# A change to a kernel

A Trainium2 kernel in raw Bass. Each change is traced through the code before it is run; then its result is given, and at the end why.

## The inputs

The reference program's inputs, by name, type and shape:

~~~text
x: float32 [32, 32, 512]
ctx_1024: float32 [32, 257, 512]
mask_1x1xSxS2_ik0: int32 [1, 1, 32, 257]
L0_xattn_Wq: float32 [512, 512]
L0_xattn_bq: float32 [512]
L0_xattn_Wk: float32 [512, 512]
L0_xattn_bk: float32 [512]
L0_xattn_Wv: float32 [512, 512]
L0_xattn_bv: float32 [512]
L0_xattn_Wo: float32 [512, 512]
L0_xattn_bo: float32 [512]
L0_attn_Wq: float32 [512, 512]
L0_attn_bq: float32 [512]
L0_attn_Wk: float32 [512, 512]
L0_attn_bk: float32 [512]
L0_attn_Wv: float32 [512, 512]
L0_attn_bv: float32 [512]
L0_ffn_W1: float32 [8, 512, 2048]
L0_ffn_W2: float32 [8, 2048, 512]
L0_ffn_Wg: float32 [512, 8]
L0_ffn_bg: float32 [8]
~~~

## The kernel

This version passes the check below. Parts that the changes do not touch are left out, as marked.

~~~python
from contextlib import ExitStack
from itertools import count
import concourse.bass as bass
from concourse import mybir
F32 = mybir.dt.float32
F16 = mybir.dt.float16
I32 = mybir.dt.int32
U32 = mybir.dt.uint32
ALU = mybir.AluOpType
ACT = mybir.ActivationFunctionType
AX_X = mybir.AxisListType.X
P = 128
B, S, D = 32, 32, 512
L = 257
H = 16
DK = D // H
KC = D // P
HC = P // DK
T = B * S
NT = T // P
PB = 2
STEPS = B // PB
LAST_ROWS = 4 * PB * (D // P)
LM = 256
PAIRS = PB * KC
P_BLOCKS = 2 * KC * LM // P + 1
E, FF = 8, 2048
# ... lines 28 to 32 left out
NF = D // 2
# ... lines 34 to 36 left out
SW = 2.0 ** 12
SK = 2.0 ** 6
SP_ = 2.0 ** 12
# ... lines 40 to 44 left out
ISD = 1.0 / (float(DK) ** 0.5)
def perceiver_block(nc, i, out):
    ctx = ExitStack()
    with ctx:
        def sem(name):
            return ctx.enter_context(nc.semaphore(name))
        KB = 1024
# ... lines 52 to 58 stand in the diff
        FIRST_BANKS = (BG, BH, BA, BB)
        def size(shape, dt):
            n = 2 if dt == F16 else 4
            for x in shape:
# ... lines 63 to 78 left out
            def take(self, shape, dt, parts=P):
                v = view(self.at, shape, dt, parts)
                self.at += -(-size(shape, dt) // 32) * 32
                assert self.at <= self.end, (self.at, self.end)
                return v
        keep = Region(0, 28 * KB)
# ... lines 85 to 89 left out
        mask_bias = keep.take([L], F32)
# ... lines 91 to 95 left out
        rstd = keep.take([NT], F32)
        score_sums = keep.take([PAIRS], F32)
        sums_scaled = keep.take([PAIRS], F32)
        recip = keep.take([PAIRS], F32)
# ... lines 100 to 106 stand in the diff
        perm = keep.take([NT, CAP], F16)
        slot_iota = keep.take([CAP], F32)
        tri16 = keep.take([P], F16)
        ones16 = keep.take([P], F16)
        wg_stage = keep.take([KC, E], F32)
        wg_hl = [keep.take([KC, E], F16) for _ in range(2)]
# ... lines 113 to 118 left out
        logits, is_max, score, slot_of = (keep.take([NT, E], F32) for _ in range(4))
        onehot16 = keep.take([NT, E], F16)
        top, top2 = (keep.take([NT], F32) for _ in range(2))
        most = keep.take([1], F32)
# ... lines 123 to 126 left out
        ab = [keep.take([2, 2, 4], F16) for _ in range(2)]
        xa = Region(28 * KB, 204 * KB)
        q_off = xa.at
        qT = [xa.take([KC, T], F16) for _ in range(2)]
        wk_off = xa.at
        wk = [xa.take([KC, D], F16) for _ in range(2)]
        wv = [xa.take([KC, D], F16) for _ in range(2)]
        wo_off = xa.at
        wo = [xa.take([KC, D], F16) for _ in range(2)]
        attT = [xa.take([KC, T], F16) for _ in range(2)]
        lnT = attT
        stage_off = xa.at
        ctx_stage = [xa.take([KC, PB * LM], F32) for _ in range(2)]
        ctx_hl = [[xa.take([KC, PB * LM], F16) for _ in range(2)] for _ in range(2)]
        wq = ctx_hl[1]
# ... lines 142 to 148 stand in the diff
        p_rows = [xa.take([P_BLOCKS * P], F16) for _ in range(PB)]
        p_hl = [[z[:, n * KC * LM:(n + 1) * KC * LM].rearrange("p (c x) -> p c x", c=KC) for z in p_rows] for n in range(2)]
        p_last = [z[:, 2 * KC * LM:2 * KC * LM + LAST_ROWS].rearrange("p (r n j) -> p r n j", r=2, n=2) for z in p_rows]
        pt_off = xa.at
        pT = [xa.take([P_BLOCKS, P], F16) for _ in range(PB)]
        p_last_f = xa.take([PAIRS], F32)
        vl_all = xa.take([STEPS, P], F16, parts=LAST_ROWS)
        vl_cur = xa.take([PAIRS, P], F16)
        att_st = [xa.take([KC, PB, S], F16) for _ in range(2)]
        klast = [xa.take([KC, B], F16) for _ in range(2)]
        ctxl_stage = xa.take([KC, B], F32)
        ctxl = [xa.take([KC, B], F16) for _ in range(2)]
        bk_col = xa.take([KC], F32)
        bv_col = xa.take([KC], F32)
        mask_int = view(sm_off, [L], I32)
        q_f = [view(pt_off + n * 2 * KB, [D], F32) for n in range(2)]
        bv_bc = [view(pt_off + 4 * KB + n * KB, [KC, P], F16) for n in range(2)]
        bo_bc = view(pt_off + 6 * KB, [D], F32)
        vlast = [view(sm_off + 2 * KB + n * KB, [D], F16, parts=B) for n in range(2)]
        bias_tile = view(sm_off + 4 * KB, [D], F32)
# ... lines 169 to 175 stand in the diff
        wt_a = [view(a, [2, D], F32) for a in a_at]
        wt_b = [view(a + W_HALF, [2, D], F32) for a in a_at]
        wt_sum = [view(a, [2, D], F32) for a in spare_at]
        wt = [[[view(base + n * W_HALF // 2, [2, D], F16) for n in range(2)] for base in (a_at[k], spare_at[k])]
              for k in range(3)]
        xhat0 = view(wt_off, [NT, D], F32)
# ... lines 182 to 185 left out
        fa = Region(stage_off, 204 * KB)
        dft_off = fa.at
        dft = [fa.take([2, 2, NF], F16) for _ in range(2)]
        idft = fa.take([KC, NF], F32)
        wf_off = fa.at
        wf = [[fa.take([KC, D], F16) for _ in range(2)] for _ in range(3)]
# ... lines 192 to 212 left out
        w_hl = [[view(at + n * PIECE // 2, [PW], F16) for n in range(2)] for at in piece_at]
# ... lines 214 to 219 left out
        hid_hl = [ea.take([FC, CAP], F16) for _ in range(2)]
        hid_f = [ea.take([2, CAP], F32) for _ in range(4)]
# ... lines 222 to 225 left out
        x2_rows = [ea.take([D], F32), ea.take([D], F32, parts=CB)]
        names = """x_landed0 x_landed1 x_landed2 ident_landed consts_landed wq_landed wk_landed wv_landed wo_landed ctxl_landed bias_landed
        ctx_landed0 ctx_landed1 dft_landed idft_landed wt_landed0 wt_landed1 wt_landed2 ab_landed out_landed
# ... lines 229 to 241 stand in the diff
            return lnT[n][:, :, t * P:(t + 1) * P]
        def ln1T_tile(n, t):
            return ln1T[t // HT][n][:, :, t % HT * P:(t % HT + 1) * P]
        def hl_passes(a, b):
            return ((a[0], b[0]), (a[0], b[1]), (a[1], b[0]))
        block = ctx.enter_context(nc.Block())
        @block.sync
        def _(sp):
# ... lines 250 to 254 left out
            for src, dst in ((i["ident16"], ident16), (i["bq"], bq_col), (i["bk"], bk_col),
                             (i["bv"], bv_col), (i["diag"], diag),
                             (i["own_head"], own_head)):
                sp.dma_start(dst, src).then_inc(s["consts_landed"], 16)
            for g in range(HC):
                sp.dma_start(mask_int[g * S:(g + 1) * S], i["mask"]).then_inc(s["consts_landed"], 16)
# ... lines 261 to 286 left out
            def p_transposed(m):
                for b in range(PB):
                    sp.wait_ge(s["p_lo"], m * 8 + (4 + 4 * b))
                    sp.wait_ge(s["p_last_ready"], m * 2 + (1 + b))
                    if m > 0:
                        sp.wait_ge(s["pv_ps"], m * 2 - 1 + b)
                    sp.dma_start_transpose(pT[b], p_rows[b]).then_inc(s[f"pt_landed{b}"], 16)
            def load_ctx(st, par):
                sp.wait_ge(s["split_lo"], st - 1)
                sp.dma_start(ctx_stage[par], i["ctx_t"][st]).then_inc(s[f"ctx_landed{par}"], 16)
            load_ctx(2, 0)
            for m in range(STEPS):
# ... lines 299 to 301 left out
                if m + 3 == STEPS:
                    sp.wait_ge(s["split_lo"], STEPS)
# ... lines 304 to 306 left out
            def load_piece(n, e, k):
                src = i["w1"] if k < 4 else i["w2"]
                at = piece_stage(n, k)
                sp.dma_start(e_stage[at], src[bass.ds(e * 4 + k % 4, 1)].rearrange("a p x -> p (a x)")
                             ).then_inc(s[f"e_landed{at}"], 16)
            sp.wait_ge(s["fold_ps"], 3 * KC)
            sp.wait_ge(s["pv_free"], STEPS * PB)
            for k in range(PIECES - 1):
                sp.wait_ge(s["e_lo"], from_zero(k - 3))
# ... lines 316 to 344 left out
        def _(pool):
# ... lines 346 to 354 left out
            g.memset(vl_cur, 0.0).then_inc(s["last_zero"], 1)
            for n in range(KC * 2):
                pool.wait_ge(s["q_f32"], n + 1)
                half, c = divmod(n, KC)
                g.tensor_copy(qT[0][:, c, half * D:(half + 1) * D], q_f[n % 2]).then_inc(s["q_hi"], 1)
# ... lines 360 to 362 left out
            for b in range(PB):
                g.memset(p_rows[b][:, 2 * KC * LM:], 0.0).then_inc(s["last_zero"], 1)
# ... lines 365 to 371 left out
            def last_keys(m, b):
                js = slice(b * KC, b * KC + KC)
                pool.wait_ge(s["recip_done"], m * 2 + (1 + b))
                pool.sem_inc(s["pool_waits"], 1)
                g.tensor_tensor(p_last_f[:, js], sm[:, js, LM], recip[:, js], ALU.mult).then_inc(s["last_f32"], 1)
                pool.wait_ge(s["last_f32"], m * 2 + (1 + b))
                pool.sem_inc(s["pool_waits"], 1)
                both = p_last_f[:, js].unsqueeze(1).broadcast_to((P, 2, KC))
                g.tensor_copy(p_last[b][:, :, 0, js], both).then_inc(s["last_f16"], 1)
                pool.wait_ge(s["last_f16"], m * 2 + (1 + b))
                pool.sem_inc(s["pool_waits"], 1)
                g.tensor_tensor(p_last[b][:, :, 1, js], both, p_last[b][:, :, 0, js], ALU.subtract
# ... lines 384 to 389 stand in the diff
                    g.tensor_tensor(vl_cur[0:LAST_ROWS],
# ... lines 391 to 408 stand in the diff
                    for n in range(2):
                        last = g.tensor_copy(attT[n][:, :, bass.ds(st * (PB * S) - PB * S, PB * S)],
                                             att_st[n].rearrange("p c b q -> p c (b q)"))
                    last.then_inc(s["att_copied"], 1)
                if cur and prev:
                    last_keys(st, 0)
            step(0, prev=False)
            pool.wait_ge(s["bias_done"], 1)
            pool.wait_ge(s["ln_out"], NT)
            g.tensor_tensor(x_tok, x_tok, bias_tile.unsqueeze(1).broadcast_to((P, NT, D)), ALU.add
                            ).then_inc(s["x_biased"], 1)
            last_keys(0, 0)
# ... lines 421 to 423 left out
            with pool.Fori(1, STEPS // 2 - 1) as k:
# ... lines 425 to 442 left out
            def scatter(n, e):
                pool.wait_ge(s["y_out"], n + 1)
                pool.sem_inc(s["pool_waits"], 1)
# ... lines 446 to 455 left out
            def expert(n, e):
                if e + 1 < E:
                    pool.wait_ge(s["xt_ps"], n)
                    pool.sem_inc(s["pool_waits"], 1)
# ... lines 460 to 468 left out
            def round_(r, first=False):
                pool.wait_ge(s["ids_done"], r + 1)
                pool.sem_inc(s["pool_waits"], 1)
# ... lines 472 to 477 left out
                pool.sem_inc(s["pool_waits"], 1)
# ... lines 479 to 485 left out
        def _(act):
            a = nc.scalar
            def hi(dst, src, scale):
                return a.activation(dst, src, ACT.Copy, scale=scale)
            def weight_hi(dst, src, landed):
                act.wait_ge(s[landed], 16)
                hi(dst[0], src, SW).then_inc(s["w_hi"], 1)
# ... lines 493 to 500 left out
            for n in range(KC * 2):
# ... lines 502 to 506 left out
                act.wait_ge(s["q_lo"], from_zero(n - 1))
                c = n % KC
                a.activation(q_f[n % 2], (BC, BD)[n % 2][:], ACT.Identity, bias=bq_scaled[:, c:c + 1],
                             scale=1.0 / SW).then_inc(s["q_f32"], 1)
                if n == 4:
                    act.wait_ge(s["ctxl_landed"], 16)
                    hi(ctxl[0], ctxl_stage, SX).then_inc(s["ctxl_split"], 1)
                    act.wait_ge(s["ab_split"], 1)
                    hi(ab[0], ab_sd, SW).then_inc(s["ab_split"], 1)
# ... lines 516 to 518 left out
                if n == 6:
                    act.wait_ge(s["ctx_landed0"], 16)
                    hi(ctx_hl[0][0], ctx_stage[0], SX).then_inc(s["split_hi"], 1)
            act.wait_ge(s["last_ps"], 1)
            hi(klast[0], BE[:, 0:KC * B].rearrange("p (c b) -> p c b", c=KC), SK / (SX * SW)).then_inc(s["last_hi"], 1)
            act.wait_ge(s["last_ps"], 2)
            hi(vlast[0], BF[0:B, :], 1.0 / SW).then_inc(s["last_hi"], 1)
            def mixing_weights_hi(k, n):
# ... lines 527 to 529 left out
                hi(wt[k][n][0], (wt_sum[k], wt_b[k])[n], SW).then_inc(s["wt_hi"], 1)
            def fold_hi(n):
                act.wait_ge(s["fold_ps"], n + 1)
                hi(wf[n // KC][0][:, n % KC, :], FOLD_BANKS[n % 4][:], SF / (SW * SW)).then_inc(s["fold_hi"], 1)
            def step(st, par, landed, cur=True, prev=True, nxt=True, mixing=None):
                n0 = st * 8
# ... lines 536 to 542 stand in the diff
                        fold_hi(2 * c + 1)
# ... lines 544 to 550 stand in the diff
                    act.wait_ge(s["s_neg"], m * 2 + 1 + b)
                    for j in range(b * KC, b * KC + KC):
                        a.activation(sm[:, j, :], sm[:, j, :], ACT.Exp, bias=neg_max[:, j:j + 1],
                                     scale=ISD / (SX * SK), accum_out=score_sums[:, j:j + 1]
                                     ).then_inc(s["exp_done"], 1)
                def p_hi(m, b):
# ... lines 557 to 575 stand in the diff
                    hi(ctx_hl[1 - par][0], ctx_stage[1 - par], SX).then_inc(s["split_hi"], 1)
                k_hi(2)
                k_hi(3)
                if mixing is not None:
# ... lines 580 to 597 stand in the diff
            with act.Fori(1, STEPS // 2 - 1) as k:
                step(k * 2, 0, k * 16 + 16)
                step(k * 2 + 1, 1, k * 16 + 32)
            step(STEPS - 2, 0, STEPS // 2 * 16, mixing=1)
            step(STEPS - 1, 1, 0, nxt=False, mixing=2)
            step(STEPS, 0, 0, cur=False, nxt=False)
            act.wait_ge(s["abias_ps"], 1)
            hi(dft_bias, BG[:, 0:KC * 4].rearrange("p (c m) -> p c m", c=KC), 1.0 / (SW * SW)).then_inc(s["abias_done"], 1)
            def piece_hi(n, k):
                at = piece_stage(n, k)
                act.wait_ge(s[f"e_landed{at}"], piece_landed(n, k))
                hi(w_hl[k][0], e_stage[at], SG if k < 4 else S2).then_inc(s["e_hi"], 1)
            tokens_hi(ln1T_tile, NT, 0)
            act.wait_ge(s["abias_done"], 1)
            def l2_split(t):
# ... lines 613 to 616 left out
                hi(l2_tile(0, t), l2_f[:, t, :], 1.0).then_inc(s["l2_hi"], 1)
# ... lines 618 to 621 left out
            for n, (m, c, half) in enumerate(SPEC_ORDER):
# ... lines 623 to 629 left out
                if n == 18:
                    act.wait_ge(s["gate_landed"], 16 * 8)
                    hi(wg_hl[0], wg_stage, SG).then_inc(s["wg_split"], 1)
# ... lines 633 to 652 left out
            def expert(n, prev=True, nxt=True):
                for k in range(FC // 2):
                    act.wait_ge(s["h_ps"], n * 8 + k + 1)
                    act.wait_ge(s["h_lo"], from_zero(n * 8 + k - 3))
# ... lines 657 to 659 left out
                    hi(hid_hl[0][:, 2 * k:2 * k + 2, :], hid_f[k % 4], SH).then_inc(s["h_hi"], 1)
# ... lines 661 to 666 left out
                for c in range(KC):
# ... lines 668 to 670 left out
                    hi(yT[:, c, :], (BC, BD)[c % 2][:, 0:CAP], 1.0 / (S2 * SH)).then_inc(s["y_done"], 1)
# ... lines 672 to 686 left out
        def _(dve):
            v = nc.vector
            chain = count(1)
            def lo(dst, src, scale, h):
                return v.scalar_tensor_tensor(dst, src, scale, h, ALU.mult, ALU.subtract)
            def variances(ts, scale=1.0):
# ... lines 693 to 696 left out
                v.tensor_scalar(var_eps[:, ts[0]:ts[-1] + 1], mean_var[:, ts[0]:ts[-1] + 1, 1], EPS, scale, ALU.add,
                                ALU.mult).then_inc(s["ln_var"], 1)
            def normalise(n, dst):
                dve.wait_ge(s["ln_rstd"], n + 1)
                for t in LN_GROUPS[n]:
                    v.tensor_scalar(dst[:, t, :], x_tok[:, t, :], mean_var[:, t, 0:1], rstd[:, t:t + 1],
                                    ALU.subtract, ALU.mult).then_inc(s["ln_out"], 1)
# ... lines 704 to 708 left out
            def weight_lo(n, w, src):
                dve.wait_ge(s["w_hi"], n + 1)
                lo(w[1], src, SW, w[0]).then_inc(s["w_lo"], 1)
# ... lines 712 to 721 left out
            dve.wait_ge(s["consts_landed"], 16 * (6 + HC))
            v.tensor_scalar(bq_scaled, bq_col, SX, None, ALU.mult).then_inc(s["bq_done"], 1)
# ... lines 724 to 728 left out
            v.tensor_scalar(k_bias[0], bk_all, SK, None, ALU.mult).then_inc(s["chain_dve"], 1)
# ... lines 730 to 732 left out
            def query_lo(n):
                half, c = divmod(n, KC)
                cols = slice(half * D, (half + 1) * D)
                dve.wait_ge(s["q_hi"], n + 1)
                v.tensor_tensor(qT[1][:, c, cols], q_f[n % 2], qT[0][:, c, cols], ALU.subtract).then_inc(s["q_lo"], 1)
# ... lines 738 to 743 left out
            v.tensor_scalar(bv_bc[0], bv_all, SW, None, ALU.mult).then_inc(s["chain_dve"], 1)
# ... lines 745 to 752 left out
            lo(ctxl[1], ctxl_stage, SX, ctxl[0]).then_inc(s["ctxl_split"], 1)
            dve.wait_ge(s["ab_split"], 2)
            lo(ab[1], ab_sd, SW, ab[0]).then_inc(s["ab_split"], 1)
# ... lines 756 to 760 left out
            lo(ctx_hl[0][1], ctx_stage[0], SX, ctx_hl[0][0]).then_inc(s["split_lo"], 1)
# ... lines 762 to 766 left out
            lo(vlast[1], BF[0:B, :], 1.0 / SW, vlast[0]).then_inc(s["last_lo"], 1)
            dve.wait_ge(s["bias_landed"], 16)
            dve.wait_ge(s["bias_ps"], 1)
            v.scalar_tensor_tensor(bias_tile, BG[:], 1.0 / (SW * SW), bo_bc, ALU.mult, ALU.add
                                   ).then_inc(s["bias_done"], 1)
            def mixing_weights_lo(k, n):
                dve.wait_ge(s["wt_hi"], 2 * k + n + 1)
                lo(wt[k][n][1], (wt_sum[k], wt_b[k])[n], SW, wt[k][n][0]).then_inc(s["wt_lo"], 1)
            def fold_lo(n):
                dve.wait_ge(s["fold_hi"], n + 1)
                lo(wf[n // KC][1][:, n % KC, :], FOLD_BANKS[n % 4][:], SF / (SW * SW), wf[n // KC][0][:, n % KC, :]
                   ).then_inc(s["fold_free"], 1)
            def step(st, par, cur=True, prev=True, nxt=True, mixing=None):
                n0 = st * 8
# ... lines 781 to 787 stand in the diff
                        fold_lo(2 * c + 1)
# ... lines 789 to 800 stand in the diff
                def maxima(b):
                    js = slice(b * KC, b * KC + KC)
                    dve.wait_ge(s["s_free"], n0 + 4 + 4 * b)
                    v.reduce_max(row_max[:, js], sm[:, js, :], AX_X).then_inc(s["s_max"], 1)
                    dve.wait_ge(s["s_max"], st * 2 + 1 + b)
                    v.tensor_scalar(neg_max[:, js], row_max[:, js], -ISD / (SX * SK), None, ALU.mult
                                    ).then_inc(s["s_neg"], 1)
                def reciprocals(m, b):
                    js = slice(b * KC, b * KC + KC)
                    dve.wait_ge(s["exp_done"], m * 8 + 4 + 4 * b)
                    v.tensor_scalar(sums_scaled[:, js], score_sums[:, js], 1.0 / SP_, None, ALU.mult
                                    ).then_inc(s["sums_sc"], 1)
                    dve.wait_ge(s["sums_sc"], m * 2 + 1 + b)
                    v.reciprocal(recip[:, js], sums_scaled[:, js]).then_inc(s["recip_done"], 1)
                def p_lo(m, b):
                    for j in range(b * KC, b * KC + KC):
                        dve.wait_ge(s["p_hi"], m * 8 + 1 + j)
# ... lines 818 to 833 stand in the diff
                k_lo(1)
                k_lo(2)
                if nxt:
                    dve.wait_ge(s["split_hi"], st + 2)
                    lo(ctx_hl[1 - par][1], ctx_stage[1 - par], SX, ctx_hl[1 - par][0]).then_inc(s["split_lo"], 1)
                k_lo(3)
# ... lines 840 to 849 stand in the diff
                    if prev:
                        dve.wait_ge(s["last_f32"], st * 2)
# ... lines 852 to 875 stand in the diff
                step(k * 2, 0)
                step(k * 2 + 1, 1)
            step(STEPS - 2, 0, mixing=1)
            step(STEPS - 1, 1, nxt=False, mixing=2)
            step(STEPS, 0, cur=False, nxt=False)
            def x1(t):
                dve.wait_ge(s["wo_ps"], t + 1)
                v.scalar_tensor_tensor(x_tok[:, t, :], (BE, BF, BA, BB)[t % 4][:], 1.0 / (SX * SW), x_tok[:, t, :],
                                       ALU.mult, ALU.add).then_inc(s["x1_done"], 1)
# ... lines 885 to 901 left out
            def piece_lo(n, k):
                dve.wait_ge(s["e_hi"], n * 8 + k + 1)
                lo(w_hl[k][1], e_stage[piece_stage(n, k)], SG if k < 4 else S2, w_hl[k][0]).then_inc(s["e_lo"], 1)
            rr, ii, ri, ir = (bind_sums[:, n] for n in range(4))
            a1, a2, b2 = (lhs_bind[:, n] for n in range(3))
            def bind(half, parity):
# ... lines 908 to 912 left out
                v.tensor_tensor(prod, k_, v_, ALU.mult).then_inc(s["products"], 1)
# ... lines 914 to 917 left out
                v.tensor_tensor(prod[:, 1], k_[:, 1], v_[:, 0], ALU.mult).then_inc(s["products"], 1)
# ... lines 919 to 921 left out
                at = (slice(None), parity, bs)
# ... lines 923 to 925 left out
                if parity == 0:
                    last.then_inc(s["chain_dve"], 1)
                    dve.wait_ge(s["chain_dve"], next(chain))
                    at = (slice(0, 1), 0, bs)
# ... lines 930 to 951 left out
            def x2(t):
                bank = (BA, BB, BE, BF)[t % 4]
                even, odd = bank[:, 0:NF], bank[:, NF:D]
# ... lines 955 to 960 left out
                v.tensor_tensor(both[:, 1], both[:, 1], odd, ALU.subtract).then_inc(s["x2_done"], 1)
# ... lines 962 to 982 left out
            lo(wg_hl[1], wg_stage, SG, wg_hl[0]).then_inc(s["wg_split"], 1)
# ... lines 984 to 986 left out
            for n, (t, u) in ((5, LN_GROUPS[5]), (6, LN_GROUPS[6])):
# ... lines 988 to 991 left out
                if n == 5:
                    dve.wait_ge(s["ln_rstd"], n + 1)
                    v.scalar_tensor_tensor(shift[:, t:u + 1], mean_var[:, t:u + 1, 0], -1.0, rstd[:, t:u + 1],
                                           ALU.mult, ALU.mult).then_inc(s["l2_shift"], 1)
# ... lines 996 to 1005 left out
            v.scalar_tensor_tensor(
                logits, BC[:, 0:NT * E].rearrange("p (t e) -> p t e", e=E), 1.0 / (SX * SG), by_tile(bg_bc),
                ALU.mult, ALU.add).then_inc(s["chain_dve"], 1)
# ... lines 1009 to 1013 left out
            v.tensor_tensor(score, is_max, by_tile(rank_order), ALU.mult).then_inc(s["chain_dve"], 1)
# ... lines 1015 to 1019 left out
            v.tensor_tensor(own_ids, onehot16.unsqueeze(3).broadcast_to((P, NT, E, 2)),
                            tok_ids.unsqueeze(2).broadcast_to((P, NT, E, 2)), ALU.mult).then_inc(s["own_done"], 1)
            dve.wait_ge(s["rank_ps"], 1)
            v.scalar_tensor_tensor(slot_of, BD[:, 0:NT * E].rearrange("p (t e) -> p t e", e=E), 1.0, onehot16,
                                   ALU.add, ALU.mult).then_inc(s["chain_dve"], 1)
# ... lines 1025 to 1038 left out
            def gathered(n):
                dve.wait_ge(s["xt_ps"], n)
                for z in range(2):
                    v.tensor_copy(xs[:, z].rearrange("p c x -> p (c x)"),
                                  (BG, BH)[z][:].bitcast(F16)[:, 0:KC * CAP]).then_inc(s["xs_done"], 1)
# ... lines 1044 to 1050 left out
            def rows_out(n):
# ... lines 1052 to 1054 left out
                v.tensor_tensor(y_rows[1], BF[0:CB, :], x2_rows[1], ALU.add).then_inc(s["y_out"], 1)
# ... lines 1056 to 1075 left out
            def round_(r, first):
                if first:
                    slots(slot_of[:, :, 0])
                    dve.wait_ge(s["count_ps"], 1)
                    v.reduce_max(most, BE[:, 0:E], AX_X).then_inc(s["chain_dve"], 1)
# ... lines 1081 to 1110 left out
        def _(pe):
            m = nc.tensor
            def product(out_ap, pairs):
                pairs = list(pairs)
                for n, (w, x) in enumerate(pairs):
                    last = m.matmul(out_ap, w, x, start=(n == 0), stop=(n == len(pairs) - 1))
                return last
            def split_product(out_ap, w, x, wi, xi):
                return product(out_ap, [(u[wi(c)], z[xi(c)]) for c in range(KC) for u, z in hl_passes(w, x)])
            def transpose_tokens(base, src, half):
                for t in range(half * HT, (half + 1) * HT):
                    pe.wait_ge(s["ln_out"], base + t + 1)
                    pe.wait_ge(s["tr_free"], from_zero(base + t - 3))
# ... lines 1124 to 1126 left out
            def queries(ns):
                for n in ns:
                    half, c = divmod(n, KC)
                    pe.wait_ge(s["q_f32"], from_zero(n - 1))
                    split_product((BC, BD)[n % 2][:], wq, lnT,
                                  lambda k: (slice(None), k, slice(c * P, (c + 1) * P)),
                                  lambda k: (slice(None), k, slice(half * D, (half + 1) * D))).then_inc(s["q_ps"], 1)
# ... lines 1134 to 1160 left out
            split_product(BF[0:B, :], ctxl, wv, lambda k: (slice(None), k, slice(None)),
                          lambda k: (slice(None), k, slice(None))).then_inc(s["last_ps"], 1)
            pe.wait_ge(s["w_lo"], 4)
            split_product(BG[:], bv_bc, wo, lambda k: (slice(None), k, slice(None)),
                          lambda k: (slice(None), k, slice(None))).then_inc(s["bias_ps"], 1)
            def fold(n):
                mm, c = divmod(n, KC)
                if n in (0, 2):
                    pe.wait_ge(s["s_free"], STEPS * 8 - (n == 0))
                if n in (1, 3):
                    pe.wait_ge(s["proj_free"], STEPS * 8 - (n == 1))
                pe.wait_ge(s["fold_free"], from_zero(n - 3))
                for parity in range(2):
                    last = product(FOLD_BANKS[n % 4][:, parity * NF:(parity + 1) * NF],
                                   [(u[:, k, c * P:(c + 1) * P], z[:, parity, k, :]) for k in range(2)
                                    for u, z in hl_passes(wt[mm][parity], dft)])
                last.then_inc(s["fold_ps"], 1)
            def step(st, par, cur=True, prev=True):
# ... lines 1179 to 1186 stand in the diff
                        fold(2 * c)
# ... lines 1188 to 1214 stand in the diff
                k_proj(1)
                if not prev:
                    pe.wait_ge(s["last_lo"], 2)
                k_proj(2)
                k_proj(3)
# ... lines 1220 to 1248 stand in the diff
                step(k * 2, 0)
                step(k * 2 + 1, 1)
            step(STEPS - 2, 0)
            step(STEPS - 1, 1)
            pe.wait_ge(s["wt_lo"], 6)
# ... lines 1254 to 1260 stand in the diff
                               [(z[:, parity, k, part * P:(part + 1) * P], u[:, parity, k, :]) for k in range(2)
                                for u, z in hl_passes(ab, dft)])
            last.then_inc(s["abias_ps"], 1)
            pe.wait_ge(s["att_copied"], STEPS)
            for t in range(NT):
                pe.wait_ge(s["x1_done"], from_zero(t - 3))
                if t == 2:
                    pe.wait_ge(s["fold_free"], 3 * KC)
                split_product((BE, BF, BA, BB)[t % 4][:], attT, wo,
                              lambda k: (slice(None), k, slice(t * P, (t + 1) * P)),
                              lambda k: (slice(None), k, slice(None))).then_inc(s["wo_ps"], 1)
# ... lines 1272 to 1277 left out
            def spectra(ns):
                for n in ns:
                    mm, c, half = SPEC_ORDER[n]
                    pe.wait_ge(s["spec_done"], from_zero(n - 1))
                    split_product((BC, BD)[n % 2][:], wf[mm], ln1T[half],
                                  lambda k: (slice(None), k, slice(c * P, (c + 1) * P)),
                                  lambda k: (slice(None), k, slice(None))).then_inc(s["spec_ps"], 1)
            def back(t, parity):
                pe.wait_ge(s["x2_done"], from_zero(t - 3))
# ... lines 1287 to 1290 left out
            def gate_transpose(t):
                pe.wait_ge(s["l2_lo"], t + 1)
                pe.wait_ge(s["lt_done"], from_zero(t - 1))
                bank = (BG, BH)[t % 2][:].bitcast(F16)
# ... lines 1295 to 1339 left out
            product(BE[:, 0:E], [(ones16, onehot16[:, k, :]) for k in range(NT)]).then_inc(s["count_ps"], 1)
# ... lines 1341 to 1354 left out
            def token_transposes(n):
                pe.wait_ge(s["x_rows_landed"], n * 32)
                for part, (lo_, hi_) in enumerate(((0, P), (P, CAP))):
                    for z in range(2):
                        bank = (BG, BH)[z][:].bitcast(F16)
# ... lines 1360 to 1364 left out
            def rows(n):
# ... lines 1366 to 1371 left out
            def expert(n, prev=True, nxt=True, first=False):
                pe.wait_ge(s["xs_done"], n * 2 + 2)
                for k in range(FC // 2):
                    pe.wait_ge(s["e_lo"], n * 8 + k // 2 + 1)
                    pe.wait_ge(s["gelu_done"], from_zero(n * 8 + k - 3))
                    if k == 2:
                        pe.wait_ge(s["y_out"], from_zero(n - 1))
                    for f in range(2):
                        at = (2 * k + f) % 4 * P
# ... lines 1381 to 1387 left out
                for c in range(KC):
                    pe.wait_ge(s["e_lo"], n * 8 + 5 + c)
                    pe.wait_ge(s["y_done"], from_zero(n * 4 + c - 1))
# ... lines 1391 to 1422 left out
def host_constants():
    import numpy as np
    n = np.arange(D)
    f = np.concatenate([np.arange(0, NF, 2), np.arange(1, NF, 2)])
    ang = 2 * np.pi * ((n[:, None] * f[None, :]) % D) / D
    h = NF // 2
    fwd = np.concatenate([np.cos(ang)[:, :h], -np.sin(ang)[:, :h], np.cos(ang)[:, h:], -np.sin(ang)[:, h:]], 1)
    fwd[:, h] = np.where(n % 2, -1.0, 1.0)
# ... lines 1431 to 1433 left out
    fs = fwd[:NF] * SW
    hi = fs.astype(np.float16)
    dft16 = np.stack([hi, (fs - hi).astype(np.float16)])
    def chunks(a):
        return np.ascontiguousarray(a.reshape(KC, P, -1).swapaxes(0, 1))
    return {
        "dft16": np.ascontiguousarray(dft16.reshape(2, 2, P, 2, NF).transpose(0, 2, 3, 1, 4)),
# ... lines 1441 to 1447 stand in the diff
        "rank_order": np.tile(np.arange(E, 0, -1, dtype=np.float32), (P, 1)),
        "tok_ids": np.stack([np.arange(T), np.arange(T) - 2 * T], 1).reshape(NT, P, 2).swapaxes(0, 1).astype(np.float16),
        "id_offset": np.tile(np.array([0, 2 * T], np.float32), (P, 1)),
        "diag": np.tile(np.eye(PAIRS, dtype=np.float32), (LAST_ROWS // PAIRS, 1)),
    }
def lay_out(x, ctx_1024, mask_1x1xSxS2_ik0, L0_xattn_Wq, L0_xattn_bq, L0_xattn_Wk, L0_xattn_bk, L0_xattn_Wv,
            L0_xattn_bv, L0_xattn_Wo, L0_xattn_bo, L0_attn_Wq, L0_attn_bq, L0_attn_Wk, L0_attn_bk, L0_attn_Wv,
            L0_attn_bv, L0_ffn_W1, L0_ffn_W2, L0_ffn_Wg, L0_ffn_bg):
    import numpy as np
    a = np.asarray
    def chunks(w):
        return np.ascontiguousarray(a(w).reshape(KC, P, -1).swapaxes(0, 1))
    def column(b):
        return np.ascontiguousarray(a(b).reshape(KC, P).T)
    c = a(ctx_1024)
    main = c[:, :LM].reshape(STEPS, PB, LM, KC, P).transpose(0, 4, 3, 1, 2).reshape(STEPS, P, KC, PB * LM)
    last = c[:, LM].reshape(B, KC, P).transpose(2, 1, 0)
# ... lines 1465 to 1493 left out
~~~

## The check

Each version is built for the chip and then run in the instruction-level simulator with its race detector on. The run must end, and the outputs must be finite and agree with the reference within bounds. A version can fail by a data race, a semaphore race, a deadlock, NaN or inf, wrong values, a read of memory that it has not written, or a refusal by the build. The simulator fills memory that was never written with NaN and refuses most reads of bytes that still belong to an earlier tile.

## Change 1, to the kernel above

~~~diff
--- before.py
+++ after.py
@@ -52,7 +52,9 @@
         arena = ctx.enter_context(nc.sbuf_tensor("arena", [P, 204 * KB // 4], F32))
         banks = [ctx.enter_context(nc.psum_tensor(f"bank{n}", [P, 512], F32)) for n in range(8)]
         BA, BB, BC, BD, BE, BF, BG, BH = banks
-        proj_banks = (BA, BB, BE, BF)
+        PROJ_BANKS = (BA, BB, BE)
+        SCORE_BANKS = (BC, BD, BF, BH)
+        HALF = P // 2
         TR_BANKS = (BE, BF, BG, BH)
         FOLD_BANKS = (BC, BA, BD, BB)
         H_BANKS = (BA, BB, BE, BF)
@@ -100,7 +102,7 @@
         row_max = keep.take([PAIRS], F32)
         neg_max = keep.take([PAIRS], F32)
         diag = keep.take([PAIRS], F32, parts=LAST_ROWS)
-        own_head = keep.take([HC], F32)
+        own_head = keep.take([2], F32)
         dft_bias = keep.take([KC, 4], F32)
         lhs_bind = keep.take([3, 2, B], F32)
         bind_sums = keep.take([4, 2, B], F32)
@@ -142,7 +144,7 @@
         kT_off = xa.at
         kT = [xa.take([KC, PB, L + 1], F16) for _ in range(2)]
         v_hl = [xa.take([PB * 2, D], F16) for _ in range(2)]
-        q_bd = [xa.take([KC, PB, P], F16) for _ in range(2)]
+        q_bd = [xa.take([KC, PB, HALF], F16) for _ in range(2)]
         sm_off = xa.at
         sm = xa.take([PAIRS, L], F32)
         p_off = xa.at
@@ -169,7 +171,6 @@
         W_HALF = 4 * KB
         wt_off = 204 * KB - 7 * W_HALF
         assert wt_off >= xa.at
-        print('XA', xa.at/1024, wt_off/1024, keep.at/1024, fa.at if 0 else '')
         spare_at = [wt_off, wt_off + 2 * W_HALF, wt_off + 4 * W_HALF]
         a_at = [wt_off + (1 + 2 * n) * W_HALF for n in range(3)]
         wt_stage = [view(a, [KC, D], F32) for a in a_at]
@@ -229,13 +230,16 @@
         vlast_stored vl_landed last_zero last_f32 last_f16 p_last_ready pt_landed0 pt_landed1
         ln_var ln_rstd ln_out tr_ps tr_hi tr_free w_hi w_lo bq_done q_ps q_f32 q_hi q_lo ctxl_split last_ps last_hi last_lo
         bias_ps bias_done x_biased proj_ps proj_hi proj_free split_hi split_lo s_ps s_free s_max s_neg exp_done
-        sums_sc recip_done p_hi p_lo q_ready vl_ready pv_ps pv_hi pv_free att_copied
+        sums_sc recip_done p_hi p_lo q_ready vl_ready pe_waits pv_ps pv_hi pv_free att_copied
         wo_ps x1_done fold_ps fold_hi fold_free wt_sums ab_split abias_ps abias_done wt_hi wt_lo spec_ps spec_done
         products unbound irfft_ps x2_done chain_dve chain_pool pool_waits
         gate_landed l2_shift l2_normal x2_stored l2_stored x_rows_landed own_done xt_ps ids_ps wg_split l2_hi l2_lo lt_ps lt_done logits_ps onehot_done rank_ps count_ps routed
         e_landed0 e_landed1 e_landed2 e_landed3 e_landed4 e_landed5 e_landed6 e_landed7 e_hi e_lo perm_done first_ps xs_done h_ps gelu_done h_hi h_lo
         y_ps y_done yt_ps y_out ids_done rows_landed scattered ranks_moved""".split()
         s = {n: sem(n) for n in names}
+        def proj_bank(n):
+            return PROJ_BANKS[n % 3]
+        pv_rows = BG[:, 0:PAIRS * S].rearrange("p (b c q) -> p c b q", b=PB, c=KC)
         def from_zero(count):
             return max(count, 0) if isinstance(count, int) else count
         def lnT_tile(n, t):
@@ -384,6 +388,19 @@
                                 ).then_inc(s["p_last_ready"], 1)
             def step(st, cur=True, prev=True):
                 if prev:
+                    last_keys(st - 1, 1)
+                if cur:
+                    pool.wait_ge(s["s_ps"], st * PAIRS)
+                    pool.sem_inc(s["pool_waits"], 1)
+                    for n in range(2):
+                        for b in range(PB):
+                            g.tensor_tensor(q_bd[n][:, :, b, :].rearrange("p c (r q) -> p c r q", r=2),
+                                            qT[n][:, :, bass.ds(st * (PB * S) + b * S, S)].unsqueeze(2)
+                                            .broadcast_to((P, KC, 2, S)),
+                                            own_head.unsqueeze(1).unsqueeze(3).broadcast_to((P, KC, 2, S)), ALU.mult)
+                        last = g.tensor_copy(kT[n][:, :, :, LM], klast[n][:, :, bass.ds(st * PB, PB)])
+                    last.then_inc(s["q_ready"], 1)
+                if prev:
                     pool.wait_ge(s["vl_landed"], 64)
                     pool.wait_ge(s["pv_ps"], from_zero(st * 2 - 2))
                     pool.sem_inc(s["pool_waits"], 1)
@@ -391,18 +408,6 @@
                                     vl_all[:, bass.ds(st - 1, 1), :].broadcast_to((LAST_ROWS, PAIRS, P)),
                                     diag.unsqueeze(2).broadcast_to((LAST_ROWS, PAIRS, P)), ALU.mult
                                     ).then_inc(s["vl_ready"], 1)
-                    last_keys(st - 1, 1)
-                if cur:
-                    pool.wait_ge(s["s_ps"], st * PAIRS)
-                    pool.sem_inc(s["pool_waits"], 1)
-                    for n in range(2):
-                        for b in range(PB):
-                            g.tensor_tensor(q_bd[n][:, :, b, :].rearrange("p c (r q) -> p c r q", r=HC),
-                                            qT[n][:, :, bass.ds(st * (PB * S) + b * S, S)].unsqueeze(2)
-                                            .broadcast_to((P, KC, HC, S)),
-                                            own_head.unsqueeze(1).unsqueeze(3).broadcast_to((P, KC, HC, S)), ALU.mult)
-                        last = g.tensor_copy(kT[n][:, :, :, LM], klast[n][:, :, bass.ds(st * PB, PB)])
-                    last.then_inc(s["q_ready"], 1)
                 if prev:
                     pool.wait_ge(s["pv_free"], st * 2)
                     pool.sem_inc(s["pool_waits"], 1)
@@ -536,7 +541,7 @@
                 def k_hi(c):
                     if cur:
                         act.wait_ge(s["proj_ps"], n0 + c + 1)
-                        hi(kT[0][:, c, :, 0:LM], proj_banks[c][:].rearrange("p (b x) -> p b x", b=PB),
+                        hi(kT[0][:, c, :, 0:LM], proj_bank(c)[:].rearrange("p (b x) -> p b x", b=PB),
                            SK / (SX * SW)).then_inc(s["proj_hi"], 1)
                     else:
                         fold_hi(2 * c)
@@ -544,7 +549,7 @@
                 def v_hi(t):
                     if cur:
                         act.wait_ge(s["proj_ps"], n0 + 5 + t)
-                        hi(v_hl[0][:, t, :], proj_banks[t][:], 1.0 / SW).then_inc(s["proj_hi"], 1)
+                        hi(v_hl[0][:, t, :], proj_bank(KC + t)[:], 1.0 / SW).then_inc(s["proj_hi"], 1)
                     else:
                         fold_hi(8 + t)
                 def exp(m, b):
@@ -557,19 +562,12 @@
                     act.wait_ge(s["recip_done"], m * 2 + 1 + b)
                     for j in range(b * KC, b * KC + KC):
                         hi(p_hl[0][b][:, j - b * KC, :], sm[:, j, 0:LM], recip[:, j:j + 1]).then_inc(s["p_hi"], 1)
-                def attention_hi(b):
-                    act.wait_ge(s["pv_ps"], st * 2 - 1 + b)
-                    for r in range(HC):
-                        rows = slice(r * DK, (r + 1) * DK)
-                        last = hi(att_st[0][rows, :, b, :],
-                                  (BG, BH)[b][rows, :].rearrange("p (c x) -> p c x", c=KC)[:, :, r * S:(r + 1) * S],
-                                  1.0 / SP_)
-                    last.then_inc(s["pv_hi"], 1)
-                if prev:
-                    exp(st - 1, 1)
-                k_hi(0)
+                def attention_hi():
+                    act.wait_ge(s["pv_ps"], st * 2)
+                    hi(att_st[0], pv_rows, 1.0 / SP_).then_inc(s["pv_hi"], 1)
                 if prev:
                     p_hi(st - 1, 1)
+                k_hi(0)
                 k_hi(1)
                 if nxt:
                     act.wait_ge(s[f"ctx_landed{1 - par}"], landed)
@@ -580,18 +578,18 @@
                     mixing_weights_hi(mixing, 0)
                 if prev:
                     act.wait_ge(s["att_copied"], from_zero(st - 1))
-                    attention_hi(0)
-                v_hi(0)
-                if prev:
-                    attention_hi(1)
+                    attention_hi()
                 if mixing is not None:
                     mixing_weights_hi(mixing, 1)
+                v_hi(0)
+                if cur:
+                    exp(st, 0)
                 v_hi(1)
                 if cur:
-                    exp(st, 0)
+                    p_hi(st, 0)
                 v_hi(2)
                 if cur:
-                    p_hi(st, 0)
+                    exp(st, 1)
                 v_hi(3)
             step(0, 0, 16, prev=False)
             step(1, 1, 32, mixing=0)
@@ -781,7 +779,7 @@
                 def k_lo(c):
                     if cur:
                         dve.wait_ge(s["proj_hi"], n0 + c + 1)
-                        lo(kT[1][:, c, :, 0:LM], proj_banks[c][:].rearrange("p (b x) -> p b x", b=PB),
+                        lo(kT[1][:, c, :, 0:LM], proj_bank(c)[:].rearrange("p (b x) -> p b x", b=PB),
                            SK / (SX * SW), kT[0][:, c, :, 0:LM]).then_inc(s["proj_free"], 1)
                     else:
                         fold_lo(2 * c)
@@ -789,12 +787,12 @@
                 def v_lo(t):
                     if cur:
                         dve.wait_ge(s["proj_hi"], n0 + 5 + t)
-                        lo(v_hl[1][:, t, :], proj_banks[t][:], 1.0 / SW, v_hl[0][:, t, :]
+                        lo(v_hl[1][:, t, :], proj_bank(KC + t)[:], 1.0 / SW, v_hl[0][:, t, :]
                            ).then_inc(s["proj_free"], 1)
                     else:
                         fold_lo(8 + t)
                 def scores(j):
-                    bank = (BC, BD)[j % 2]
+                    bank = SCORE_BANKS[j % 4]
                     dve.wait_ge(s["s_ps"], n0 + j + 1)
                     v.scalar_tensor_tensor(sm[:, j, :], bank[:, 0:L], bank[:, L:L + 1], mask_bias,
                                            ALU.add, ALU.add).then_inc(s["s_free"], 1)
@@ -818,16 +816,9 @@
                         v.scalar_tensor_tensor(p_hl[1][b][:, j - b * KC, :], sm[:, j, 0:LM], recip[:, j:j + 1],
                                                p_hl[0][b][:, j - b * KC, :], ALU.mult, ALU.subtract
                                                ).then_inc(s["p_lo"], 1)
-                def attention_lo(b):
-                    dve.wait_ge(s["pv_hi"], st * 2 - 1 + b)
-                    for r in range(HC):
-                        rows = slice(r * DK, (r + 1) * DK)
-                        last = lo(att_st[1][rows, :, b, :],
-                                  (BG, BH)[b][rows, :].rearrange("p (c x) -> p c x", c=KC)[:, :, r * S:(r + 1) * S],
-                                  1.0 / SP_, att_st[0][rows, :, b, :])
-                    last.then_inc(s["pv_free"], 1)
-                if prev:
-                    reciprocals(st - 1, 1)
+                def attention_lo():
+                    dve.wait_ge(s["pv_hi"], st)
+                    lo(att_st[1], pv_rows, 1.0 / SP_, att_st[0]).then_inc(s["pv_free"], 2)
                 k_lo(0)
                 if prev:
                     p_lo(st - 1, 1)
@@ -840,10 +831,7 @@
                 if mixing is not None:
                     mixing_weights_lo(mixing, 0)
                 if prev:
-                    attention_lo(0)
-                v_lo(0)
-                if prev:
-                    attention_lo(1)
+                    attention_lo()
                 if mixing is not None:
                     mixing_weights_lo(mixing, 1)
                 if cur:
@@ -852,24 +840,22 @@
                     else:
                         dve.wait_ge(s["x_biased"], 1)
                         dve.wait_ge(s["vlast_stored"], 32)
-                    scores(0)
-                    scores(1)
+                    for j in range(KC):
+                        scores(j)
+                    maxima(0)
+                v_lo(0)
+                if cur:
+                    reciprocals(st, 0)
                 v_lo(1)
                 if cur:
-                    scores(2)
-                    scores(3)
-                    maxima(0)
-                    scores(4)
-                    scores(5)
-                    reciprocals(st, 0)
+                    for j in range(KC, PAIRS):
+                        scores(j)
+                    maxima(1)
                 v_lo(2)
                 if cur:
-                    scores(6)
-                    scores(7)
-                    maxima(1)
+                    p_lo(st, 0)
+                    reciprocals(st, 1)
                 v_lo(3)
-                if cur:
-                    p_lo(st, 0)
             step(0, 0, prev=False)
             step(1, 1, mixing=0)
             with dve.Fori(1, STEPS // 2 - 1) as k:
@@ -1179,8 +1165,8 @@
                 n0 = st * 8
                 def k_proj(c):
                     if cur:
-                        pe.wait_ge(s["proj_free"], from_zero(n0 + c - 3))
-                        split_product(proj_banks[c][:], wk, ctx_hl[par],
+                        pe.wait_ge(s["proj_free"], from_zero(n0 + (-1, 0, -2, 1)[c]))
+                        split_product(proj_bank(c)[:], wk, ctx_hl[par],
                                       lambda k: (slice(None), k, slice(c * P, (c + 1) * P)),
                                       lambda k: (slice(None), k, slice(None))).then_inc(s["proj_ps"], 1)
                     else:
@@ -1188,27 +1174,36 @@
                         fold(2 * c + 1)
                 def v_proj(t):
                     if cur:
-                        pe.wait_ge(s["proj_free"], n0 + 1 + t)
-                        split_product(proj_banks[t][:], ctx_hl[par], wv,
+                        pe.wait_ge(s["proj_free"], n0 + 2 + t)
+                        split_product(proj_bank(KC + t)[:], ctx_hl[par], wv,
                                       lambda k: (slice(None), k, slice(t * P, (t + 1) * P)),
                                       lambda k: (slice(None), k, slice(None))).then_inc(s["proj_ps"], 1)
                     else:
                         fold(8 + t)
                 def attention(b):
                     for c in range(KC):
-                        cols = slice(c * P, (c + 1) * P)
-                        j = b * KC + c
-                        pairs = [(v_hl[u][:, b * 2 + kt, cols], pT[b][:, (z * KC + c) * 2 + kt, :])
+                        pairs = [(v_hl[u][:, b * 2 + kt, c * P:(c + 1) * P], pT[b][:, (z * KC + c) * 2 + kt, :])
                                  for kt in range(2) for u, z in ((0, 0), (0, 1), (1, 0))]
-                        pairs.append((vl_cur[:, j, :], pT[b][:, P_BLOCKS - 1, :]))
-                        last = product((BG, BH)[b][:, cols], pairs)
+                        pairs.append((vl_cur[:, b * KC + c, :], pT[b][:, P_BLOCKS - 1, :]))
+                        cols = slice((b * KC + c) * S, (b * KC + c + 1) * S)
+                        for n, (w, x) in enumerate(pairs):
+                            for r in range(HC):
+                                own = slice(r * DK, (r + 1) * DK)
+                                at = (r + 2 * (c % 2)) % HC
+                                last = m.matmul(BG[own, cols], w[:, own], x[:, at * S:(at + 1) * S],
+                                                start=(n == 0), stop=(n == len(pairs) - 1))
                     last.then_inc(s["pv_ps"], 1)
-                def scores(j):
-                    b, c = divmod(j, KC)
-                    pe.wait_ge(s["s_free"], from_zero(n0 + j - 1))
-                    product((BC, BD)[j % 2][:, 0:L + 1],
-                            [(u[:, c, b, :], z[:, c, b, :]) for u, z in hl_passes(q_bd, kT)]
-                            ).then_inc(s["s_ps"], 1)
+                def scores(b):
+                    for c in range(0, KC, 2):
+                        pe.wait_ge(s["s_free"], from_zero(n0 + b * KC + c - 2))
+                        pe.sem_inc(s["pe_waits"], 1)
+                        tiles = [(c + odd, r, (r + odd) % 2) for odd in range(2) for r in range(2)]
+                        for n, (u, z) in enumerate(hl_passes(q_bd, kT)):
+                            for cc, r, at in tiles:
+                                rows = slice(r * HALF, (r + 1) * HALF)
+                                last = m.matmul(SCORE_BANKS[cc][at * HALF:(at + 1) * HALF, 0:L + 1], u[rows, cc, b, :],
+                                                z[rows, cc, b, :], start=(n == 0), stop=(n == 2))
+                        last.then_inc(s["s_ps"], 2)
                 if cur:
                     pe.wait_ge(s["split_lo"], st + 1)
                 k_proj(0)
@@ -1220,29 +1215,19 @@
                 if prev:
                     pe.wait_ge(s["vl_ready"], st)
                     pe.wait_ge(s["pv_free"], from_zero(st * 2 - 2))
-                    pe.wait_ge(s["pt_landed0"], st * 16)
-                    attention(0)
-                v_proj(0)
-                if prev:
-                    pe.wait_ge(s["pt_landed1"], st * 16)
-                    attention(1)
+                    for b in range(PB):
+                        pe.wait_ge(s[f"pt_landed{b}"], st * 16)
+                        attention(b)
                 if cur:
                     pe.wait_ge(s["q_ready"], st + 1)
                     pe.wait_ge(s["proj_free"], n0 + 4)
                     scores(0)
-                    scores(1)
+                v_proj(0)
                 v_proj(1)
                 if cur:
-                    scores(2)
-                    scores(3)
+                    scores(1)
                 v_proj(2)
-                if cur:
-                    scores(4)
-                    scores(5)
                 v_proj(3)
-                if cur:
-                    scores(6)
-                    scores(7)
             step(0, 0, prev=False)
             step(1, 1)
             with pe.Fori(1, STEPS // 2 - 1) as k:
@@ -1254,7 +1239,7 @@
             pe.wait_ge(s["dft_landed"], 32)
             step(STEPS, 0, cur=False)
             pe.wait_ge(s["ab_split"], 3)
-            pe.wait_ge(s["pv_free"], STEPS * PB - 1)
+            pe.wait_ge(s["pv_free"], STEPS * PB)
             for c in range(KC):
                 parity, part = divmod(c, 2)
                 last = product(BG[:, c * 4:(c + 1) * 4],
@@ -1441,7 +1426,7 @@
         "idft": chunks(inv[:, :NF].astype(np.float32)),
         "ident": np.eye(P, dtype=np.float32),
         "ident16": np.eye(P, dtype=np.float16),
-        "own_head": np.repeat(np.eye(HC, dtype=np.float32), DK, 0),
+        "own_head": np.tile(np.repeat(np.eye(2, dtype=np.float32), DK, 0), (2, 1)),
         "slot_iota": np.tile(np.arange(1, CAP + 1, dtype=np.float32), (P, 1)),
         "tri16": np.triu(np.ones((P, P), np.float16), 1),
         "ones16": np.ones((P, P), np.float16),
~~~

### Trace

1. Diff, in order.
   - Banks: projections rotate over BA, BB, BE; scores use BC, BD, BF, BH; PV output uses BG alone.
   - `own_head` becomes [P, 2], and `q_bd` becomes [KC, PB, 64]. The print goes.
   - `pe_waits`, `proj_bank` and `pv_rows` are added.
   - Pool: `last_keys(st-1,1)` and the `q_bd` build move ahead of the `vl_cur` build.
   - ACT: `exp(st,1)` moves into step st, one `attention_hi` serves both batches, and `mixing_weights_hi(mixing,1)` moves before `v_hi(0)`.
   - DVE: `reciprocals(.,1)` moves into step st, one `attention_lo` adds 2 to `pv_free`, and scores and maxima are regrouped.
   - PE: new `proj_free` thresholds, attention in 32-column tiles, and scores in 64x64 tiles with `s_ps` +2.
   - Tail: the wait on `pv_free` becomes 32. Host: `own_head` changes.

2. Projection banks. k0..k3 take BA, BB, BE, BA and v0..v3 take BB, BE, BA, BB. `proj_free` reads n0+c+1 after k_c and n0+5+t after v_t.
   - k0 needs the previous v2 freed (n0-1), k1 the previous v3 (n0), k2 the previous v1 (n0-2), k3 needs k0 (n0+1). The tuple (-1, 0, -2, 1) gives exactly these.
   - v0 needs k1 (n0+2), v1 needs k2 (n0+3), v2 needs k3 (n0+4), v3 needs v0 (n0+5). `n0 + 2 + t` matches all four.
   - At step 0 `from_zero` clamps. BE also carried the last-key product, and `pe.wait_ge(s["last_lo"], 2)` precedes `k_proj(2)`.

3. Score banks. A pair (c, c+1) of batch b reuses banks last read by pair members j-4, whose frees bring `s_free` to n0+4b+c-2. That is the threshold waited for: for st=2, b=1, c=2 it is 20, frees through j=3 of that step. First use of BF at step 0 follows `last_lo` 2. BH held token transposes; the queries consume their split result, but part of that stretch (1134-1160) is left out. `q_ready` needs the Pool copies of q_f, downstream of the queries.

4. Are the tiles legal and non-colliding? The order is (c,r0,at0), (c,r1,at1), (c+1,r0,at1), (c+1,r1,at0): four distinct array tiles with K=64, M=64 and starts 0 or 64. Two row tiles write bank c together, but partitions 0-63 and 64-127 differ. The Trainium skill's PSUM page measures the collision per bank and quadrant, while quoting a stricter vendor statement per bank. No quadrant here gets two row tiles. Each `start` clears only the two quadrants of its own tile, so the interleaved groups keep their bits.

5. Do the heads land properly? `own_head` is 1 for r = (p//32)%2. `q_bd` column r*32+q in partition half h is therefore head 2h+r. Even c puts half h at partitions 64h; odd c at 64(1-h). Attention reads block `(r + 2 * (c % 2)) % HC`: for odd c, head 0 reads block 2 and head 3 reads block 1. That agrees. The mask repeats every 32 rows, so the swap does not disturb it. The last-key rows follow the same partition order.

6. PV groups. For each (b, c), four quadrants accumulate seven products in columns (b*4+c)*32. A later c starts only after the earlier c has finished, and clearing bits leaves data. `pv_rows` as p c b q matches `att_st` [KC, PB, S]; partition r*32+d is head r's row. The view has three free dims: `own_ids` is already a Vector operation with three free dims, and it builds. Its exact limit for `scalar_tensor_tensor` is not printed.

7. Semaphore amounts. `pv_hi` gains 1 per step and reads st at `dve.wait_ge(s["pv_hi"], st)`. `pv_free` gains 2, so Pool's st*2, PE's st*2-2 and SP's 32 stay reachable. `s_ps` jumps 0, 2, 4; DVE's waits 1 and 2 are both met by the pair's last matmul, and matmuls complete in program order per the Trainium skill's TensorE page. Its overview lists a step of 1 for compute semaphores, while a step of 2 is not stated to be refused; some risk remains.

8. Pool move: does `last_keys(st-1,1)` overwrite `p_last[1]` before the transpose of m=st-2 has read it? The old guard, `pv_ps` at st*2-2, now comes later. But Pool itself waited in step st-1 on `pv_free` >= (st-1)*2, which requires attention of m=st-2 and hence `pt_landed1`. It is ordered. The same holds for `p_hi(st-1,1)`: `recip_done` 2st follows `attention_lo` of step st-1 on DVE. `p_hi(st,0)` follows `attention_hi`, whose `pv_ps` >= 2st covers transpose m=st-1.

9. `sm` reuse. DVE's step-st scores follow `p_lo(st-1,1)`, which waited for every `p_hi`, and `last_f32` >= 2st. So ACT and Pool have finished with the old rows, and DVE's own reads are covered by `attention_lo`'s wait on `pv_hi`, behind the transposes that waited for `p_lo`. `exp(st,b)` waits `s_neg` 2st+1+b. `reciprocals(st,1)` overwrites `recip` after the same `last_f32` wait, and `score_sums` is rewritten only after maxima, later than the old reciprocals.

10. `v_hl` and `kT`. `v_hi(0)` stands after `attention_hi`, so all attention reads are past. `k_hi(0)` waits on `proj_ps` n0+1, which follows the previous scores on PE. `q_bd` is rebuilt after `s_ps` = 8st. Attention's next BG write waits `pv_free` 2st-2.

11. Deadlock walk, step st.
    - PE: k0-k3, attention, scores(0), v0, v1, scores(1), v2, v3.
    - ACT: p_hi(prev,1), k0, k1, split, k2, k3, attention, v0, exp0, v1, p_hi0, v2, exp1, v3.
    - DVE: k0, p_lo(prev,1), k1, k2, split, k3, attention, scores 0-3, max0, v0, recip0, v1, scores 4-7, max1, v2, p_lo0, recip1, v3.
    - PE's k3 needs only k0's free. Attention needs the transposes, fed by p_lo(prev,1) and Pool's first action. v_lo0 needs v_hi0, recip0 needs exp0, v_lo1 needs v_hi1 after exp0, v_lo2 needs v_hi2 after p_hi0 after recip0, and recip1 needs exp1 after max1. PE's v3 needs only v_lo0. No cycle. Pool's `vl_cur` waits for earlier attention, and its q build for earlier scores.

12. Tail. Fold 0 (BC) waits `s_free` 127, beyond the needed 125; fold 1 (BA) waits `proj_free` 127, exactly v2's; folds 2 and 3 wait 128. Fold 8 follows attention on PE, ACT and DVE alike. BG's bias product waits `pv_free` 32. WO banks BE and BF are free since folds 2 and 3 waited on 128.

13. Space and names. `q_bd` shrinks by 1 KB each, moving `sm_off` down 2 KB; the views on `sm_off` and `pt_off` move with it, and the dft/wf region sits on `stage_off`. The `e_stage` placement is left out. The waits inside `mixing_weights_hi` (527-529) are left out too.

14. Weighing: no fault follows from the printed lines. The riskiest new accesses are the score tiles in shared banks, closed by distinct quadrants in `tiles`, and the earlier `p_last[1]` write, closed by Pool's own wait on `pv_free`. The leftover doubts are the increment of 2 and unseen overlays. The forecast is a pass.

Verdict before the run: it passes the check (chance of passing: 82 in 100).

### Result

The version was refused by the build.

~~~text
AssertionError: scalar_tensor_tensor: in0 lowers to [[512, 128], [32, 4], [128, 2], [1, 32]], which has 3 free dimensions of more than one element; the compiler back end takes at most two besides the partition dimension (contiguous dimensions merge: slice or rearrange the operand so that they do, or issue one scalar_tensor_tensor per outer index) (the compiler back end: "ScalarTensorTensor instruction requires 2D or 3D inputs")
  line 860, in _: step(1, 1, mixing=0)
  line 834, in step: attention_lo()
  line 821, in attention_lo: lo(att_st[1], pv_rows, 1.0 / SP_, att_st[0]).then_inc(s["pv_free"], 2)
  line 689, in lo: return v.scalar_tensor_tensor(dst, src, scale, h, ALU.mult, ALU.subtract)
~~~

## Trying a fix

The message refuses `in0` of the `scalar_tensor_tensor` in `attention_lo`, first reached at `step(1, 1, mixing=0)` because step 0 has `prev=False`. Change 1's `pv_rows` stores columns as (b c q) but reads them as c, b, q: c steps 32 with count 4, b steps 128 with count 2, q steps 1 with count 32. No neighbouring pair merges, so three free dimensions remain where two are allowed. Step 6 of the trace left this limit open. The repair puts BG's columns in the order of `att_st`, so batch b, chunk c belongs at (c * PB + b) * S. Both the view and `cols` in PE's `attention` must change. This keeps the single instruction; splitting it by batch would also build. The other changed `lo` operands have at most two free dimensions.

~~~diff
--- before.py
+++ after.py
@@ -240,5 +240,5 @@
         def proj_bank(n):
             return PROJ_BANKS[n % 3]
-        pv_rows = BG[:, 0:PAIRS * S].rearrange("p (b c q) -> p c b q", b=PB, c=KC)
+        pv_rows = BG[:, 0:PAIRS * S].rearrange("p (c b q) -> p c b q", b=PB, c=KC)
         def from_zero(count):
             return max(count, 0) if isinstance(count, int) else count
@@ -1186,5 +1186,5 @@
                                  for kt in range(2) for u, z in ((0, 0), (0, 1), (1, 0))]
                         pairs.append((vl_cur[:, b * KC + c, :], pT[b][:, P_BLOCKS - 1, :]))
-                        cols = slice((b * KC + c) * S, (b * KC + c + 1) * S)
+                        cols = slice((c * PB + b) * S, (c * PB + b + 1) * S)
                         for n, (w, x) in enumerate(pairs):
                             for r in range(HC):
~~~

The view now steps 64, 32, 1 over counts 4, 2, 32, so its free dimensions merge into one run of 256, as those of `att_st` do. The eight 32-column slots stay disjoint, and every group finishes before the next one starts in its quadrant, so no partial sum is lost. No count or space total changes. The refusal came before the PE program was built, so its 64-row tiles, the `s_ps` increment of 2 and left-out overlays remain doubts. A pass is still likelier. Chance of passing: 75 in 100.

The patched version passed the check.

The run confirms the recounted cause: with the view and `cols` both reordered, the version builds and passes, though it was not run on a chip. The patch cures the fault for the check and gives up no overlap and no part of the change. The doubts about PE's score tiles, the `s_ps` increment of 2 and the left-out overlays did not show in the check. No run tested either hunk alone, and splitting the instruction by batch was not tried.

## Why change 1 failed

By the message's rule, an operand of this instruction may keep two free dimensions after contiguous ones merge. Before the change, `attention_lo` issued one `lo` per head on a slice of a bank, `[:, :, r * S:(r + 1) * S]`, and wrote `att_st[1][rows, :, b, :]`. Each of these has two free dimensions, which kept the lines within the limit.

On a chip. The build refuses this version, so no program exists and nothing reaches a chip.

The trace in hindsight. Step 6 went wrong. It reached the right operand, counted "three free dims", and excused them with "`own_ids` is already a Vector operation with three free dims, and it builds". That operation is a `tensor_tensor`; the refused one is a `scalar_tensor_tensor`, and the limit belongs to the instruction. The step then noted that the limit is not printed, yet step 14 left this doubt out of its weighing.

The printed code gave a hint: the removed `attention_lo` kept to two free dimensions, and no printed `scalar_tensor_tensor` of the passing kernel needs three after merging.

Step 7 doubted the increments of 2. The patched version keeps them on `s_ps` and `pv_free`, and it passed.

To carry over. When a change replaces per-slice Vector instructions by one over a permuted view, write out each operand's steps and counts, merge what is contiguous, and compare the remaining free dimensions with the limit of that very instruction: `scalar_tensor_tensor` takes two, whatever a `tensor_tensor` accepts.
